# A change to a kernel

A Trainium2 kernel in raw Bass. Each change is traced through the code before it is run; then its result is given, and at the end why.

## The inputs

From the reference program:

~~~python
kernel_name = 'mk_xattn_ffn_d1_seqx_r4_23e59d'
~~~

The reference program's inputs, by name, type and shape:

~~~text
x: float32 [8, 256, 256]
ctx_768: float32 [8, 256, 192]
L0_xattn_Wq: float32 [256, 256]
L0_xattn_Wk: float32 [256, 192]
L0_xattn_Wv: float32 [256, 192]
L0_xattn_Wo: float32 [256, 256]
L0_xattn_bo: float32 [256]
L0_ffn_gw: float32 [256, 32]
L0_ffn_gb: float32 [32]
L0_ffn_w1: float32 [32, 256, 128]
L0_ffn_b1: float32 [32, 128]
L0_ffn_w3: float32 [32, 256, 128]
L0_ffn_b3: float32 [32, 128]
L0_ffn_w2: float32 [32, 128, 256]
L0_ffn_b2: float32 [32, 256]
L0_ffn_sw1: float32 [256, 256]
L0_ffn_sb1: float32 [256]
L0_ffn_sw3: float32 [256, 256]
L0_ffn_sb3: float32 [256]
L0_ffn_sw2: float32 [256, 256]
L0_ffn_sb2: float32 [256]
~~~

## The kernel

This version passes the check below. Parts that the changes do not touch are left out, as marked.

~~~python
from contextlib import ExitStack
import concourse.bass as bass
from concourse import mybir
F32 = mybir.dt.float32
F32R = mybir.dt.float32r
BF16 = mybir.dt.bfloat16
I32 = mybir.dt.int32
U16 = mybir.dt.uint16
U32 = mybir.dt.uint32
ALU = mybir.AluOpType
ACT = mybir.ActivationFunctionType
X = mybir.AxisListType.X
P = 128
BATCHES, LQ, D = 8, 256, 256
DKV = 192
HEADS, HD = 4, 64
TOKENS = BATCHES * LQ
TPB = LQ // P
TILES = TOKENS // P
KD = D // P
KC = DKV // 2
EXPERTS, INTER, TOPK = 32, 128, 4
# ... lines 23 to 26 left out
REGION = P + TOKENS
DISPATCH_ROWS = EXPERTS * REGION
ROW = D + 2 * EXPERTS
UNROLL = 6
HALF_STEP = UNROLL // 2
SLOT_TILES = -(-((TOKENS * TOPK + EXPERTS * (P - 1)) // P) // UNROLL) * UNROLL
LAST = SLOT_TILES // UNROLL - 1
LEAST = -(-(TOKENS * TOPK // P) // UNROLL) - 2
OUT_ROWS = TOKENS
# ... lines 36 to 44 stand in the diff
class Steps:
    def __init__(self, eng, sem):
        self.eng, self.sem, self.base, self.n, self.at = eng, sem, 0, 0, {}
    def body(self, base):
        self.base, self.n, self.at = base, 0, {}
    def did(self, ins, name):
        ins.then_inc(self.sem, 1)
        self.n += 1
        self.at[name] = self.n
    def count(self, name):
        return self.base + self.at[name]
    def need(self, name):
        self.eng.wait_ge(self.sem, self.count(name))
def spread(ap, axis, n):
    ap = ap.unsqueeze(axis)
    shape = list(ap.shape)
    shape[axis] = n
    return ap.to_broadcast(shape)
def product3(pe, y, stationary, moving, start, stop):
    for n, (w, x) in enumerate(((0, 0), (0, 1), (1, 0))):
        ins = pe.matmul(y, stationary[w], moving[x], start=start and n == 0, stop=stop and n == 2)
    return ins
def run_slots(eng, steps, slot, begin=lambda i, final=0: None):
    more, whole = steps
    assert LEAST * UNROLL >= 8
    begin(0)
    for u in range(-2, UNROLL):
        slot(0, u)
    with eng.Fori(1, LAST) as i:
        with eng.If(i < more + LEAST):
            begin(i)
            for u in range(UNROLL):
                slot(i, u)
    begin(more, UNROLL)
# ... lines 79 to 81 left out
    with eng.Else():
        for u in range(UNROLL + 3):
            slot(more, u, UNROLL)
def values(eng, regs, row, last):
    eng.load(regs, row)
    return [eng.snap(r, min_val=0, max_val=last) for r in regs]
def steps_of(eng, steps):
    return [eng.value_load(steps[0:1, n:n + 1], min_val=0, max_val=LAST - LEAST) for n in range(2)]
class TileExperts:
# ... lines 91 to 94 left out
    def move(self, to, of):
        self.eng.reg_mov(self.at[to], self.at[of])
        self.held[to] = self.eng.snap(self.at[to], min_val=0, max_val=WORD_MAX)
    def load(self, to, row):
        self.held[to], = values(self.eng, [self.at[to]], self.words[0:1, bass.ds(row, 1)], WORD_MAX)
# ... lines 100 to 109 left out
    def of(self, u, d):
        n = u + d
        return (self.held[n // UNROLL] >> (16 * (n % UNROLL // 3) + 5 * (n % 3))) & (EXPERTS - 1)
def lies(i, u, d, final):
    return not (isinstance(i, int) and i * UNROLL + u + d < 0) and not (final and u + d >= final)
def ring(i, u, d, final):
    past = LEAST if final else 0
    return i * UNROLL + (past * UNROLL + u + d), (u + d) % UNROLL, i + (past + (u + d) // UNROLL)
def build(nc, a, out):
    with ExitStack() as ctx:
        def sb(name, shape, dt=F32):
            return ctx.enter_context(nc.sbuf_tensor(name, shape, dt))
        places = {}
        def slab(name, size):
            room = sb(name, [P, size])
            places[name] = nc.sbuf_base - 4 * size
            return room
        def within(name, shape, place, first):
            return nc.alloc_sbuf_tensor_at(name, [P, *shape], F32R, offset=places[place] + 4 * first)
        def sem(name):
            return ctx.enter_context(nc.semaphore(name))
        dispatch = nc.dram_tensor("dispatch", [DISPATCH_ROWS + IDLE * P, ROW], F32, kind="Internal").ap()
        shares = nc.dram_tensor("shares", [SHARES + (EXPERTS + IDLE) * P, D], F32, kind="Internal").ap()
        W13 = KD * 2 * INTER
        EC = EXPERTS // BATCHES
# ... lines 135 to 141 stand in the diff
        sw13_low = sb("sw13_low", [P, KD, 2 * SHARED], F32R)
        sw2_high = sb("sw2_high", [P, KS, D], F32R)
        sw2_low = sb("sw2_low", [P, KS, D], F32R)
        sb13 = sb("sb13", [P, 2 * KS])
        b13 = sb("b13", [P, 2, EXPERTS])
        b2 = sb("b2", [EXPERTS + 1, D])
        gw = sb("gw", [P, KD, EXPERTS])
        gb = sb("gb", [P, EXPERTS])
        bo = slab("bo", D)
        bo_parts = sb("bo_parts", [P, D], BF16)
        part_rows = sb("part_rows", [P, P], BF16)
# ... lines 153 to 159 stand in the diff
        earlier = sb("earlier", [P, P], BF16)
        ones = sb("ones", [P, P], BF16)
        lower = sb("lower", [P, GROUPS, GROUPS])
        iota_e = sb("iota_e", [P, EXPERTS])
        region0 = sb("region0", [P, EXPERTS])
        iota_p = sb("iota_p", [P, 1])
        cw = sb("cw", [P, TILES, EXPERTS + 1])
        rstd1 = sb("rstd1", [P, TILES])
        nmr1 = sb("nmr1", [P, TILES])
        mv1 = sb("mv1", [P, TILES, 2])
        st1 = sb("st1", [P, TILES, 6])
        rsq = sb("rsq", [P, 2, TILES])
# ... lines 172 to 186 left out
        xn = part(TPB, D)
# ... lines 188 to 190 left out
        v_sb = part(2, 2, D)
        probs = part(TPB, HEADS, LQ)
        pT = part(TPB, 2, HEADS, P)
        att = part(TPB, D)
# ... lines 195 to 197 left out
        e_w13 = part(UNROLL, W13)
# ... lines 199 to 201 left out
        e_x = shared_in[:, 0:UNROLL * ROW].rearrange("p (r d) -> p r d", r=UNROLL)
        e_y = shared_in[:, UNROLL * ROW:UNROLL * (ROW + D)].rearrange("p (r d) -> p r d", r=UNROLL)
        E_X_CHUNKS = -(-UNROLL * ROW // (KD * LQ))
        work = slab("work", 4 * KD * D + 2 * TPB * ROW + KD * LQ)
# ... lines 206 to 215 left out
        e_meta = work[:, 2048:2048 + UNROLL]
        e_weight, e_index = e_x[:, :, D:D + EXPERTS], e_x[:, :, D + EXPERTS:ROW]
# ... lines 218 to 224 left out
        wk_high, wk_low, wv_high, wv_low = (within(n, [KD, D], "w", late0 + at) for n, at in
                                            (("wk_high", 2048), ("wk_low", 2560), ("wv_high", 3072), ("wv_low", 3584)))
        sw13 = w_slab[:, late0 + 4608:late0 + 5632].rearrange("p (k n) -> p k n", k=KD)
        sw2 = w_slab[:, late0 + 5632:late0 + 6144].rearrange("p (k n) -> p k n", k=KS)
# ... lines 229 to 251 left out
        beats = sb("beats", [P, TPB, GROUPS, GROUPS])
        ties = sb("ties", [P, TPB, GROUPS, GROUPS])
        grank = sb("grank", [P, TPB, GROUPS])
        keep = sb("keep", [P, TPB, GROUPS])
        keep1 = sb("keep1", [P, TPB, GROUPS])
# ... lines 257 to 263 stand in the diff
        base = sb("base", [P, EXPERTS])
        rowof = sb("rowof", [P, TPB, EXPERTS])
        row_now = sb("row_now", [P, TPB, TOPK])
        slot_now = sb("slot_now", [P, 2, TPB * TOPK], U32)
        cnt = nc.alloc_sbuf_tensor_at("cnt", [P, 3, PAD + EXPERTS], F32, offset=places["bo"])
        cnti = nc.alloc_sbuf_tensor_at("cnti", [P, EXPERTS], I32, offset=places["bo"] + 4 * 3 * (PAD + EXPERTS))
        cols = nc.alloc_sbuf_tensor_at("cols", [P, 4], F32, offset=places["bo"] + 4 * (3 * PAD + 4 * EXPERTS))
        table = nc.alloc_sbuf_tensor_at("table", [1, 2, P], I32, offset=places["picked"])
        packed = nc.alloc_sbuf_tensor_at("packed", [1, 2 * BODIES + 2], U16, offset=places["picked"])
# ... lines 273 to 278 stand in the diff
        psF = ctx.enter_context(nc.psum_tensor("psF", [P, 3, 512], F32))
        psG = ctx.enter_context(nc.psum_tensor("psG", [P, 512], F32))
        names = """x0_in x1_in xr_in wk_in wv_in wq_in wo_in gate_in bias_in shared_in w_in
            consts v_steps p_steps padding_ready
            norm1 xn_ready xnT_psum xnT_ready q_psum k_psum v_psum q_ready k_ready v_ready
            scores_psum nmax_ready probs_ready pT_psum pT_ready att_psum att_ready attT_psum
            attT_ready proj_psum bias_split x1_ready xn2_ready xn2T_psum xn2T_ready xn2T_kept
            gate_psum gate_max gate_exp groups_kept masked_ready chosen_ready rank_psum rank_taken slots_ready
            cw_kept steps_ready table_cols table_psum table_ready padding_in
# ... lines 288 to 291 left out
            meta_copied shares_landed y_summed out_done""".split()
        s = {n: sem(n) for n in names}
        scattered = sem("scattered")
        ctx_in = [sem(f"ctx_in{i}") for i in range(2)]
        top_ready = [sem(f"top_ready{j}") for j in range(TPB)]
        stats_ready = [sem(f"stats_ready{j}") for j in range(TPB)]
# ... lines 298 to 305 stand in the diff
        def shared_bank(c, m):
            if c == 0:
                return psS[:, 0, :] if m else psF[:, 0, :]
            return psS[:, 2 * (c % 2) + m, :]
        def hidden_bank(u):
            return psF[:, 0, 0:2 * P] if u % 3 == 2 else psS[:, 2 + u % 3, 0:2 * P]
        def y_bank(u):
            return psG[:, 0:D] if u % 3 == 0 else psF[:, u % 3, 0:D]
        def attT_bank(b):
            return psF[:, 2, :] if isinstance(b, int) and b == BATCHES - 1 else psF[:, 0, :]
        def proj_bank(b, j):
            last = isinstance(b, int) and b == BATCHES - 1
            return psF[:, 1 if j else 2 if last else 0, 0:D]
        block = ctx.enter_context(nc.Block())
        ds = bass.ds
        MID = (2, BATCHES - 2)
        @block.sync
        def _(sp):
            xv = a["x"].rearrange("(t p) d -> p t d", p=P)
            def context(b, par):
                sp.dma_start(ctx_now[0:KC, par], a["ctxT"][:, :, ds(b * LQ, LQ)]).then_inc(ctx_in[par], 16)
# ... lines 327 to 334 left out
            sp.dma_start(bo[:, :], a["bo"].partition_broadcast(P)).then_inc(s["bias_in"], 16)
# ... lines 336 to 343 left out
            def expert_weights(b):
                sp.dma_start(w[:, ds(b * EC, EC), :], a["w"][:, ds(b * EC, EC), :]).then_inc(s["w_in"], 16)
            fronts = dispatch[0:DISPATCH_ROWS].rearrange("(e r) d -> r e d", e=EXPERTS)[0:P]
            def expert_padding(b):
                sp.dma_start(fronts[:, ds(b * EC, EC), :], spread(padding[:, :], 1, EC)).then_inc(s["padding_in"], 16)
            sp.wait_ge(s["padding_ready"], 3)
            idle = dispatch[DISPATCH_ROWS:, :].rearrange("(i p) d -> p i d", p=P)
            sp.dma_start(idle[:, :, 0:D + EXPERTS], spread(padding[:, 0:D + EXPERTS], 1, IDLE)).then_inc(s["padding_in"], 16)
            sp.dma_start(idle[:, :, D + EXPERTS:ROW], idle_index[:, :, :]).then_inc(s["padding_in"], 16)
# ... lines 353 to 363 left out
            row_regs = [sp.alloc_register(f"row{r}") for r in range(UNROLL)]
            def load(i, past=0, first=0, last=UNROLL - 1):
                rows = values(sp, row_regs[first:last + 1], table[0:1, 1, ds(i * UNROLL + (past * UNROLL + first), last + 1 - first)], DISPATCH_ROWS + (IDLE - 1) * P)
                for r in range(first, last + 1):
                    if not isinstance(i, int):
                        sp.wait_ge(s["meta_copied"], i * UNROLL + (past * UNROLL + r - UNROLL + 1))
                    sp.dma_start(e_x[:, r, :], dispatch[ds(rows[r - first], P), :]).then_inc(rows_in[r], 16)
# ... lines 371 to 374 left out
            sp.wait_ge(scattered, 16 * TPB * TOPK * BATCHES)
# ... lines 376 to 378 left out
            sp.wait_ge(s["steps_ready"], 1)
            more, whole = steps_of(sp, steps)
            with sp.Fori(1, LAST) as i:
                with sp.If(i < more + LEAST):
                    load(i)
# ... lines 384 to 395 stand in the diff
                sp.wait_ge(s["y_summed"], g + 1)
                sp.dma_start(ov[:, t:t + n, :], x[:, t:t + n, :]).then_inc(s["out_done"], 16)
                t += n
            sp.wait_ge(s["out_done"], 16 * len(GROUPED))
        @block.gpsimd
        def _(pool):
            st = Steps(pool, s["p_steps"])
            st.did(pool.memset(ident[:, :], 0.0), "ident0")
# ... lines 404 to 406 left out
            pool.affine_select(out=ident[:, :], in_=ident[:, :], compare_op=ALU.not_equal, fill=1.0, base=0,
                               pattern=[[-1, P]], channel_multiplier=1).then_inc(s["consts"], 1)
            st.need("earlier1")
            pool.affine_select(out=earlier[:, :], in_=earlier[:, :], compare_op=ALU.is_gt, fill=0.0, base=0,
                               pattern=[[1, P]], channel_multiplier=-1).then_inc(s["consts"], 1)
            st.need("lower1")
            pool.affine_select(out=lower[:, :, :], in_=lower[:, :, :], compare_op=ALU.is_gt, fill=0.0, base=0,
                               pattern=[[1, GROUPS], [-1, GROUPS]], channel_multiplier=0).then_inc(s["consts"], 1)
            pool.memset(ones[:, :], 1.0).then_inc(s["consts"], 1)
            pool.memset(cw[:, :, EXPERTS:EXPERTS + 1], 1.0).then_inc(s["consts"], 1)
            st.did(pool.memset(packing[:, :], 0.0), "packing")
            for n in range(3):
                st.need("packing")
                st.did(pool.affine_select(out=packing[:, :], in_=packing[:, :], compare_op=ALU.not_equal, fill=float(EXPERTS ** n), base=-n,
                                          pattern=[[-3, 2 * BODIES + 2]], channel_multiplier=1), "packing")
            st.need("packing")
            def count(dst, pattern, base, step):
                return pool.iota(dst, pattern=pattern, base=base, channel_multiplier=step, allow_small_or_imprecise_dtypes=True)
# ... lines 425 to 438 stand in the diff
            pool.wait_ge(s["wkv_rounded"], 1)
            rest(wk_low[0:KC], wk[0:KC], wk_high[0:KC], "wkv_split")
            pool.wait_ge(s["wkv_rounded"], 2)
            rest(wv_low[0:KC], wv[0:KC], wv_high[0:KC], "wkv_split")
# ... lines 443 to 448 left out
            with nc.allow_low_precision("the three parts add up to bo exactly"):
                st.did(pool.tensor_copy(bo_parts[:, :], bo[:, :]), "high part")
                st.need("high part")
                st.did(pool.tensor_tensor(bo[:, :], bo[:, :], bo_parts[:, :], ALU.subtract), "rest")
                st.need("rest")
                st.did(pool.tensor_copy(bo_parts[32:64, :], bo[32:64, :]), "middle part")
                st.need("middle part")
                st.did(pool.tensor_copy(bo_parts[64:, :], bo[64:, :]), "middle part")
                st.need("middle part")
                st.did(pool.tensor_tensor(bo[64:, :], bo[64:, :], bo_parts[64:, :], ALU.subtract), "rest")
                st.need("rest")
                pool.tensor_copy(bo_parts[64:, :], bo[64:, :]).then_inc(s["bias_split"], 1)
# ... lines 461 to 467 left out
            def scatter(b, par, paced=()):
                last, nth, counts = 16 * TPB * TOPK * b, b + 1, [v for _, v in paced]
                if not isinstance(b, int):
                    last, nth, *counts = (pool.snap(pool.to_reg(v), min_val=1) for v in (last, nth, *counts))
# ... lines 472 to 474 left out
                for j in range(TPB):
                    for k in range(TOPK):
                        pair = j * TOPK // 2 + k // 2
                        if paced and pair >= 1 and k % 2 == 0:
                            wait_apart(pool, s[paced[pair - 1][0]], counts[pair - 1])
                        pool.indirect_dma_start(
                            dispatch, bass.IndirectOffsetOnAxis(ap=slot_now[:, par, j * TOPK + k:j * TOPK + k + 1], axis=0),
                            xn2[:, par, j, :], None).then_inc(scattered, 16)
                pool.tensor_copy(cw[:, ds(TPB * b, TPB), 0:EXPERTS], xn2[:, par, :, D:D + EXPERTS]).then_inc(s["cw_kept"], 1)
# ... lines 484 to 507 left out
            def nth_of(i, past=0):
                n = i + (past + 1)
                return n if isinstance(i, int) else pool.snap(pool.to_reg(n), min_val=1)
            def combine(u, nth, i=None, past=0):
                if i is not None:
                    ahead = i * UNROLL + (past * UNROLL + u + 2)
                    wait_apart(pool, s["ey_psum"], ahead if isinstance(i, int) else pool.snap(pool.to_reg(ahead), min_val=1))
                wait_apart(pool, ey_ready[u], nth)
                pool.indirect_dma_start(shares, bass.IndirectOffsetOnAxis(ap=e_number[:, u:u + 1], axis=0), e_y[:, u, :],
                                        None).then_inc(added[u], 16)
            def all_added(tiles):
                for r in range(UNROLL):
                    pool.wait_ge(added[r], more * 16 + 16 * (LEAST + (1 if r < tiles else 0)))
            for u in range(UNROLL):
                combine(u, nth_of(0), 0)
            pool.wait_ge(s["steps_ready"], 1)
            more, whole = steps_of(pool, steps)
            with pool.Fori(1, LAST) as i:
                with pool.If(i < more + LEAST):
                    nth = nth_of(i)
                    for u in range(UNROLL):
# ... lines 529 to 535 left out
            with pool.Else():
                for u in range(HALF_STEP, UNROLL - 1):
                    combine(u, nth, more, LEAST)
                combine(UNROLL - 1, nth)
                all_added(UNROLL)
            pool.memset(landed[:, :], 0.0).then_inc(s["shares_landed"], 1)
        @block.scalar
        def _(act):
            def norm(b):
                if not isinstance(b, int) or b >= 1:
                    act.wait_ge(s["xnT_psum"], b)
                for j in range(TPB):
                    ins = act.activation(xn[:, j, :], x[:, ds(TPB * b + j, 1), :].rearrange("p a d -> p (a d)"), ACT.Identity,
                                         scale=rstd1[:, ds(TPB * b + j, 1)], bias=nmr1[:, ds(TPB * b + j, 1)])
# ... lines 550 to 553 left out
            def q_out(b):
                act.wait_ge(s["q_psum"], b + 1)
                act.activation(qT, psF[:, 2, :].rearrange("p (k n) -> p k n", k=KD), ACT.Copy,
                               scale=float(HD) ** -0.5).then_inc(s["q_ready"], 1)
# ... lines 558 to 616 left out
            def norm2_keep(b):
                act.wait_ge(s["xn2T_ready"], b + 1)
                act.activation(xn2T_all[:, ds(b, 1), :, :].rearrange("p a k n -> p (a k) n"), xn2T, ACT.Copy).then_inc(s["xn2T_kept"], 1)
# ... lines 620 to 658 left out
            for c in range(BATCHES):
# ... lines 660 to 675 left out
                if c == 5:
                    act.wait_ge(s["table_psum"], 1)
                    act.activation(table[0:1, 1, :], psG[0:1, 0:P], ACT.Copy).then_inc(s["table_ready"], 1)
                    act.activation(packed[0:1, :], psG[0:1, P:P + 2 * BODIES + 2], ACT.Copy).then_inc(s["table_ready"], 1)
            tile_experts = TileExperts(act, packed[0:1, :].bitcast(I32), "act_word")
            def experts(i, u, final=0):
                if lies(i, u, 2, final):
                    t, _, _ = ring(i, u, 2, final)
                    act.wait_ge(s["exT_psum"], t + 1)
                    act.activation(e_xT[:, (u + 2) % 3], psS[:, u % 2, 0:D].rearrange("p (k q) -> p k q", k=KD), ACT.Copy).then_inc(s["exT_ready"], 1)
                if lies(i, u, -1, final):
                    t, r, n = ring(i, u, -1, final)
                    if not isinstance(n, int) or n >= 1:
                        act.wait_ge(added[r], n * 16)
# ... lines 690 to 692 left out
                if lies(i, u, 0, final):
                    t, _, _ = ring(i, u, 0, final)
                    act.wait_ge(s["eh_psum"], t + 1)
                    act.activation(e_g[:, u % 3, :], hidden_bank(u)[:, 0:P], ACT.Silu,
                                   bias=b13[:, 0, ds(tile_experts.of(u, 0), 1)]).then_inc(s["eg_ready"], 1)
            act.wait_ge(s["table_ready"], 2)
            act.wait_ge(s["w_in"], 16 * (BATCHES + 1))
            act.wait_ge(s["steps_ready"], 1)
            run_slots(act, steps_of(act, steps), experts, tile_experts.begin)
        @block.tensor
        def _(pe):
            def norm_T(b):
                pe.wait_ge(s["xn_ready"], b + 1)
                for j in range(TPB):
                    for k in range(KD):
                        ins = pe.transpose(psF[:, 2, k * LQ + j * P:k * LQ + (j + 1) * P], xn[:, j, k * P:(k + 1) * P], ident[:, :])
# ... lines 709 to 736 left out
            def proj_v(b, par):
                parts, split = context(b, par)
                for t in range(2):
                    y, rows = psF[:, 0, t * D:(t + 1) * D], slice(t * P, (t + 1) * P)
# ... lines 741 to 755 left out
            def probs_T(b, j):
                pe.wait_ge(s["probs_ready"], TPB * b + (j + 1))
                for t in range(2):
                    for hp in range(HEADS):
                        ins = pe.transpose(psS[:, 2 * j + t, hp * P:(hp + 1) * P], probs[:, j, hp, t * P:(t + 1) * P], ident[:, :])
# ... lines 761 to 774 left out
            def attend_T(b, front):
                for j in range(TPB):
# ... lines 777 to 779 left out
                    for k in range(KD):
                        ins = pe.transpose(attT_bank(b)[:, j * LQ + k * P:j * LQ + (k + 1) * P], att[:, j, k * P:(k + 1) * P], ident[:, :])
# ... lines 782 to 789 left out
            def norm2_T(b, par):
                if not isinstance(b, int) or b >= 1:
                    pe.wait_ge(s["rank_taken"], b + 1)
                for j in range(TPB):
                    pe.wait_ge(s["xn2_ready"], TPB * b + (j + 1))
                    for k in range(KD):
                        ins = pe.transpose(psG[:, k * LQ + j * P:k * LQ + (j + 1) * P], xn2[:, par, j, k * P:(k + 1) * P], ident[:, :])
# ... lines 797 to 804 left out
            def ranks(b):
                pe.wait_ge(s["chosen_ready"], b + 1)
                pe.matmul(psG[:, 0:32], earlier[:, :], chosen[:, 0, :], start=True, stop=True)
                pe.matmul(psG[:, 32:64], earlier[:, :], chosen[:, 1, :], start=True, stop=False)
                pe.matmul(psG[:, 32:64], ones[:, :], chosen[:, 0, :], start=False, stop=True)
# ... lines 810 to 818 stand in the diff
                        pe.wait_ge(s["xn2T_kept"], c + 1)
                    else:
                        pe.wait_ge(s["chunk_split"], c - WHOLE + 1)
                    if c >= 2:
                        pe.wait_ge(s["sh_ready"], KS * (c - 1))
# ... lines 824 to 833 left out
            def shared_down(c, par):
# ... lines 835 to 839 left out
                for j in range(TPB):
                    ins = pe.transpose(psF[0:EXPERTS + 1, 2, j * P:(j + 1) * P], cw_now[:, j, :], ident[:, :])
# ... lines 842 to 850 left out
                for j in range(TPB):
                    y = psF[:, c % 2, j * D:(j + 1) * D]
# ... lines 853 to 862 left out
            def step(b, par, front, front2, tail, tail2):
# ... lines 864 to 879 left out
                if tail:
                    norm2_T(b - 1, 1 - par)
                attend(b, 0, par, front)
                if tail:
# ... lines 884 to 899 left out
            pe.wait_ge(s["consts"], CONSTS - 4)
# ... lines 901 to 920 left out
            for c in range(BATCHES):
# ... lines 922 to 934 left out
                if c == 5:
                    pe.wait_ge(s["table_cols"], 2)
                    pe.matmul(psG[0:1, P:P + 2 * BODIES + 2], cols[:, 0:1], packing[:, :], start=True, stop=True)
                    pe.matmul(psG[0:1, 0:P], cols[:, 1:2], ident[:, :], start=True, stop=True).then_inc(s["table_psum"], 1)
            tile_experts = TileExperts(pe, packed[0:1, :].bitcast(I32), "pe_word")
            def experts(i, u, final=0):
# ... lines 941 to 948 left out
                if lies(i, u, 0, final):
                    t, _, _ = ring(i, u, 0, final)
# ... lines 951 to 960 left out
                if lies(i, u, -2, final):
                    t, _, _ = ring(i, u, -2, final)
                    pe.wait_ge(s["em_ready"], t + 1)
                    if lies(i, u, -5, final):
                        _, r, n = ring(i, u, -5, final)
                        pe.wait_ge(ey_ready[r], n + 1)
                    pe.matmul(y_bank(u + 1), e_mT[:, (u + 1) % 3, :],
                              w[:, ds(tile_experts.of(u, -2), 1), W13:].rearrange("p a n -> p (a n)"), start=True, stop=True).then_inc(s["ey_psum"], 1)
# ... lines 969 to 971 left out
            pe.wait_ge(s["steps_ready"], 1)
            run_slots(pe, steps_of(pe, steps), experts, tile_experts.begin)
        @block.vector
        def _(dve):
            st = Steps(dve, s["v_steps"])
# ... lines 977 to 981 left out
            def rest_of_context(b, par):
                dve.wait_ge(s["ctx_rounded"], b)
                dve.tensor_tensor(ctx_low[0:KC, par], ctx_now[0:KC, par], ctx_high[0:KC, par].bitcast(F32), ALU.subtract).then_inc(s["ctx_split"], 1)
            def rsqrt_var(n, var):
                st.did(dve.tensor_scalar(rsq[:, 0, 0:n], var, EPS, None, ALU.add), "var")
            def rsqrt_half(n):
                st.need("var")
                st.did(dve.tensor_scalar(rsq[:, 1, 0:n].bitcast(I32), rsq[:, 0, 0:n].bitcast(I32), 1, None, ALU.arith_shift_right), "half")
            def rsqrt_guess(n):
                st.need("half")
                y = rsq[:, 1, 0:n].bitcast(I32)
                st.did(dve.tensor_scalar(y, y, -1.0, float(RSQRT_MAGIC), ALU.mult, ALU.add), "root")
            def newton_wy(n, tmp):
                st.need("root")
                st.did(dve.tensor_tensor(tmp, rsq[:, 0, 0:n], rsq[:, 1, 0:n], ALU.mult), "wy")
            def newton_wyy(n, tmp):
                st.need("wy")
                st.did(dve.scalar_tensor_tensor(tmp, tmp, -0.5, rsq[:, 1, 0:n], ALU.mult, ALU.mult), "wyy")
            def newton_root(n, tmp, to=None):
                st.need("wyy")
                y = rsq[:, 1, 0:n]
                st.did(dve.scalar_tensor_tensor(y if to is None else to, tmp, 1.5, y, ALU.add, ALU.mult), "root")
# ... lines 1004 to 1007 left out
            for loaded, t0, t1 in (("x0_in", 0, TPB), ("x1_in", TPB, 2 * TPB), ("xr_in", 2 * TPB, TILES)):
# ... lines 1009 to 1018 left out
                n, tmp = t1 - t0, rstd1[:, t0:t1]
# ... lines 1020 to 1022 left out
                for r in range(3):
                    newton_wy(n, tmp)
                    newton_wyy(n, tmp)
                    newton_root(n, tmp, tmp if r == 2 else None)
                st.need("root")
                dve.scalar_tensor_tensor(nmr1[:, t0:t1], mv1[:, t0:t1, 0], -1.0, rstd1[:, t0:t1], ALU.mult, ALU.mult).then_inc(s["norm1"], 1)
# ... lines 1029 to 1033 left out
            dve.wait_ge(s["consts"], CONSTS - 4)
            dve.wait_ge(s["gate_in"], 32)
            dve.tensor_copy(base[:, :], region0[:, :]).then_inc(s["rank_taken"], 1)
            def by_group(z):
                return z[:, :, :].rearrange("p t (g c) -> p (t g) c", c=GSIZE)
            def gate_logits(b):
                dve.wait_ge(s["gate_psum"], b + 1)
                st.did(dve.tensor_tensor(logit[:, :, :], psG[:, 0:TPB * EXPERTS].rearrange("p (t e) -> p t e", t=TPB),
                                         spread(gb[:, :], 1, TPB), ALU.add), "logit")
                st.need("logit")
                dve.tensor_reduce(gmax[:, :], logit[:, :, :], X, ALU.max, negate=True).then_inc(s["gate_max"], 1)
            def route_groups(b):
# ... lines 1046 to 1048 left out
                st.did(dve.tensor_tensor(score[:, :, :], gexp[:, :, :], spread(gsum[:, :], 2, EXPERTS), ALU.mult), "score")
                st.need("score")
                sv = by_group(score)
                st.did(dve.tensor_tensor(hi2[:, :, :], sv[:, :, 0:2], sv[:, :, 2:4], ALU.max), "hi2")
                st.did(dve.tensor_tensor(lo2[:, :, :], sv[:, :, 0:2], sv[:, :, 2:4], ALU.min), "lo2")
# ... lines 1054 to 1061 left out
                st.did(dve.tensor_tensor(gscore[:, :, :].rearrange("p t g -> p (t g)"), first[:, :], secnd[:, :], ALU.add), "gscore")
            def route_keep(b):
                st.need("gscore")
                other, own = spread(gscore[:, :, :], 2, GROUPS), spread(gscore[:, :, :], 3, GROUPS)
                st.did(dve.tensor_tensor(ties[:, :, :, :], other, own, ALU.is_equal), "equal")
                st.did(dve.tensor_tensor(beats[:, :, :, :], other, own, ALU.is_gt), "beats")
                st.need("equal")
                st.did(dve.tensor_tensor(ties[:, :, :, :].rearrange("p t g h -> p t (g h)"), ties[:, :, :, :].rearrange("p t g h -> p t (g h)"),
                                         spread(lower[:, :, :].rearrange("p g h -> p (g h)"), 1, TPB), ALU.mult), "ties")
                st.need("ties")
                st.did(dve.tensor_tensor(beats[:, :, :, :], beats[:, :, :, :], ties[:, :, :, :], ALU.add), "ahead")
                st.need("ahead")
                st.did(dve.tensor_reduce(grank[:, :, :], beats[:, :, :, :], X, ALU.add), "grank")
                st.need("grank")
                st.did(dve.tensor_scalar(keep[:, :, :], grank[:, :, :], TOPG - 0.5, None, ALU.is_lt), "keep")
                dve.tensor_scalar(keep1[:, :, :], grank[:, :, :], TOPG - 0.5, 1.0, ALU.is_lt, ALU.subtract).then_inc(s["groups_kept"], 1)
            def route_mask(b):
                dve.wait_ge(s["groups_kept"], b + 1)
                st.did(dve.tensor_tensor(by_group(masked), by_group(score), spread(keep[:, :, :].rearrange("p t g -> p (t g)"), 2, GSIZE), ALU.mult), "kept")
            def route_others(b):
                st.need("kept")
                dve.tensor_tensor(by_group(masked), by_group(masked), spread(keep1[:, :, :].rearrange("p t g -> p (t g)"), 2, GSIZE),
                                  ALU.add).then_inc(s["masked_ready"], 1)
            def route_best(b):
                wait_apart(dve, s["masked_ready"], b + 1)
                for j in range(TPB):
                    dve.max(top[:, j, :], masked[:, j, :]).then_inc(top_ready[j], 1)
            def route_index(b):
                for j in range(TPB):
                    wait_apart(dve, top_ready[j], b + 1)
# ... lines 1092 to 1103 stand in the diff
                with nc.allow_low_precision("zeros and ones"):
                    ins = dve.tensor_reduce(chosen[:, :, :], onehot[:, :, :, :].rearrange("p t k e -> p t e k"), X, ALU.add)
                st.did(ins, "chosen")
            def route_weights(par):
                st.need("chosen")
                dve.tensor_tensor(xn2[:, par, :, D:D + EXPERTS], score[:, :, :], chosen[:, :, :], ALU.mult).then_inc(s["chosen_ready"], 1)
            def rank_rows(b):
                dve.wait_ge(s["rank_psum"], b + 1)
                dve.wait_ge(s["rank_taken"], b + 1)
                st.did(dve.tensor_tensor(rowof[:, :, :], psG[:, 0:TPB * EXPERTS].rearrange("p (t e) -> p t e", t=TPB),
                                         spread(base[:, :], 1, TPB), ALU.add), "rowof")
            def rank_base(par):
                st.need("rowof")
                st.did(dve.tensor_tensor(base[:, :], psG[:, 64:64 + EXPERTS], base[:, :], ALU.add), "base")
                dve.tensor_copy(xn2[:, par, :, D + EXPERTS:ROW],
                                psG[:, 128:128 + TPB * EXPERTS].rearrange("p (t e) -> p t e", t=TPB)).then_inc(s["rank_taken"], 1)
            def rank_pick(j):
                st.need("rowof")
                st.did(dve.tensor_tensor(picked[:, j], onehot[:, j], spread(rowof[:, j, :], 1, TOPK), ALU.mult), f"picked{j}")
            def rank_sum():
                st.need(f"picked{TPB - 1}")
                st.did(dve.tensor_reduce(row_now[:, :, :], picked[:, :, :, :], X, ALU.add), "rows")
# ... lines 1126 to 1131 left out
            def attend_take(b, j):
                st.need("prcp")
                dve.wait_ge(s["att_psum"], TPB * b + (j + 1))
                dve.tensor_tensor(att[:, j, :].rearrange("p (h l d) -> p l h d", l=2, d=HD),
                                  psF[:, 2 - j, 0:D].rearrange("p (h l d) -> p l h d", l=2, d=HD),
                                  spread(prcp[:, j, :].rearrange("p (l h) -> p l h", l=2), 3, HD), ALU.mult).then_inc(s["att_ready"], 1)
            def rows_of(b, j):
                return x[:, ds(TPB * b + j, 1), :].rearrange("p a d -> p (a d)")
            def residual(b, j):
                dve.wait_ge(s["proj_psum"], TPB * b + (j + 1))
                dve.tensor_tensor(rows_of(b, j), proj_bank(b, j), rows_of(b, j), ALU.add).then_inc(s["x1_ready"], 1)
            def norm2(b, par, tail):
                n, tmp = TPB, rstd2[:, :]
                nth = b + 1 if isinstance(b, int) else dve.snap(dve.to_reg(b + 1), min_val=1)
                residual(b, 0)
                if tail:
# ... lines 1148 to 1153 left out
                if tail:
# ... lines 1155 to 1159 left out
                if tail:
                    route_best(b - 1)
                st.need("aggr")
                rsqrt_var(n, mv2[:, :, 1])
                if tail:
                    route_index(b - 1)
                rsqrt_half(n)
# ... lines 1167 to 1176 stand in the diff
                newton_wy(n, tmp)
                newton_wyy(n, tmp)
                if tail:
                    route_weights(1 - par)
                newton_root(n, tmp)
                newton_wy(n, tmp)
                newton_wyy(n, tmp)
                newton_root(n, tmp, rstd2[:, :])
                st.need("root")
                if not isinstance(b, int) or b >= 2:
                    dve.wait_ge(scattered, 16 * TPB * TOPK * (b - 1))
                    dve.wait_ge(s["cw_kept"], b - 1)
                for j in range(TPB):
                    dve.tensor_scalar(xn2[:, par, j, 0:D], rows_of(b, j), mv2[:, j, 0:1], rstd2[:, j:j + 1], ALU.subtract,
                                      ALU.mult).then_inc(s["xn2_ready"], 1)
                if tail:
# ... lines 1193 to 1198 left out
            def shared_hidden(c):
                for m in range(KS):
                    dve.wait_ge(s["sh_silu"], KS * c + (m + 1))
                    dve.scalar_tensor_tensor(hs[:, c % 2, m, :], shared_bank(c, m)[:, LQ:2 * LQ], sb13[:, KS + m:KS + m + 1], hs[:, c % 2, m, :],
                                             ALU.add, ALU.mult).then_inc(s["sh_ready"], 1)
            def split_hidden(c):
# ... lines 1205 to 1207 left out
                dve.tensor_tensor(hs_low[c % 2][:, :, :], hs[:, c % 2], hs_high[c % 2][:, :, :].bitcast(F32), ALU.subtract).then_inc(s["hs_split"], 1)
            def shared_add(c):
                dve.wait_ge(s["sh_out_psum"], c + 1)
                xt = x[:, TPB * c:TPB * c + TPB, :]
                dve.tensor_tensor(xt, psF[:, c % 2, :].rearrange("p (t d) -> p t d", t=TPB), xt, ALU.add).then_inc(s["sh_added"], 1)
            def step(b, par, front, front2, tail, tail2):
                if tail:
# ... lines 1215 to 1217 left out
                if tail:
                    gate_logits(b - 1)
                if tail:
                    route_groups(b - 1)
                attend_take(b, 1)
                if tail:
# ... lines 1224 to 1238 left out
            with dve.Fori(0, (MID[1] - MID[0]) // 2) as i:
                for u in range(2):
                    st.body(start + (i * (2 * STEP_COUNT) + u * STEP_COUNT))
                    step(2 * i + (MID[0] + u), u, True, True, True, True)
                    assert st.n == STEP_COUNT, st.n
            st.body(start + (MID[1] - MID[0]) * STEP_COUNT)
# ... lines 1245 to 1254 left out
            shared_hidden(3)
            split_hidden(3)
            route_mask(last)
            route_others(last)
# ... lines 1259 to 1264 stand in the diff
            shared_add(2)
            shared_hidden(4)
            split_hidden(4)
            rank_rows(last)
# ... lines 1269 to 1278 left out
            st.did(dve.scalar_tensor_tensor(cnti[:, :], base[:, :], float(P - 1), region0[:, :], ALU.add, ALU.subtract), "tokens")
            st.need("tokens")
            st.did(dve.tensor_scalar(cnti[:, :], cnti[:, :], P.bit_length() - 1, None, ALU.arith_shift_right), "tiles")
            st.need("tiles")
            st.need("cnt0")
            st.did(dve.tensor_copy(cnt[:, 0, PAD:], cnti[:, :]), "prefix0")
            k, cur, n = 1, 0, 0
            while k < EXPERTS:
                st.need(f"prefix{n}")
                n += 1
                st.did(dve.tensor_tensor(cnt[:, 1 - cur, PAD:], cnt[:, cur, PAD:], cnt[:, cur, PAD - k:PAD + EXPERTS - k], ALU.add), f"prefix{n}")
                k, cur = 2 * k, 1 - cur
            ends, other, expert, idle_row = cnt[:, cur, PAD:], cnt[:, 1 - cur, PAD:], cols[:, 2:3], cols[:, 3:4]
            tile0 = cnt[:, 2, PAD:]
            st.need(f"prefix{n}")
            st.did(dve.tensor_scalar(begun[:, :], iota_e[0:1, 2 * (LEAST + 1):2 * (LAST + 1)], float(HALF_STEP), ends[0:1, EXPERTS - 1:EXPERTS], ALU.mult, ALU.is_lt), "begun")
            st.did(dve.tensor_scalar(other, ends, iota_p[:, 0:1], None, ALU.is_le), "before")
            st.need("begun")
            st.did(dve.tensor_reduce(begun_sums[:, :], begun[:, :].rearrange("p (i h) -> p h i", h=2), X, ALU.add), "begun sums")
            st.did(dve.scalar_tensor_tensor(tile0, ends, -float(P), base[:, :], ALU.mult, ALU.add), "tile0")
# ... lines 1299 to 1306 stand in the diff
            st.did(dve.tensor_scalar(cnt[:, 1 - cur, PAD - 1:PAD], expert, EXPERTS - 0.5, idle_row, ALU.is_gt, ALU.mult), "idle")
            dve.tensor_scalar(cols[:, 0:1], expert, EXPERTS - 1.0, None, ALU.min).then_inc(s["table_cols"], 1)
            st.need("own")
            st.did(dve.tensor_tensor(other, other, tile0, ALU.mult), "tile0 of own")
            st.need("tile0 of own")
            st.need("idle")
            st.did(dve.tensor_reduce(cnt[:, 2, 0:1], cnt[:, 1 - cur, PAD - 1:], X, ALU.add), "begin")
            st.need("begin")
            dve.scalar_tensor_tensor(cols[:, 1:2], iota_p[:, 0:1], float(P), cnt[:, 2, 0:1], ALU.mult, ALU.add).then_inc(s["table_cols"], 1)
# ... lines 1316 to 1320 left out
            tile_experts = TileExperts(dve, packed[0:1, :].bitcast(I32), "dve_word", True)
            def experts(i, u, final=0):
# ... lines 1323 to 1325 left out
                if lies(i, u, -1, final):
                    t, _, _ = ring(i, u, -1, final)
# ... lines 1328 to 1330 left out
                    dve.scalar_tensor_tensor(e_mT[:, (u + 2) % 3, :], hidden_bank(u + 2)[:, P:2 * P], b13[:, 1, ds(tile_experts.of(u, -1), 1)],
                                             e_g[:, (u + 2) % 3, :], ALU.add, ALU.mult).then_inc(s["em_ready"], 1)
                if lies(i, u, 2, final):
                    dve.tensor_copy(e_w13[:, (u + 2) % UNROLL, :], w[:, ds(tile_experts.of(u, 2), 1), 0:W13].rearrange("p a n -> p (a n)")).then_inc(s["ew_ready"], 1)
                if lies(i, u, -3, final):
                    t, r, n = ring(i, u, -3, final)
                    dve.wait_ge(s["ey_psum"], t + 1)
                    dve.wait_ge(s["meta_copied"], t + 1)
                    dve.tensor_scalar(e_y[:, r, :], y_bank(u), e_meta[:, r:r + 1], None,
                                      ALU.mult).then_inc(ey_ready[r], 1)
            dve.wait_ge(s["table_ready"], 2)
# ... lines 1342 to 1357 stand in the diff
def kernel(**inputs):
    import numpy as np
    import concourse.bacc as bacc
    from concourse import mybir as mb
    from concourse.bass_utils import run_bass_kernel_spmd
# ... lines 1363 to 1366 left out
    laid = {
        "x": g["x"].reshape(TOKENS, D),
        "ctxT": _halves(g["ctx_768"].reshape(TOKENS, DKV).T),
        "wq": _halves(t["Wq"].T), "wk": _halves(t["Wk"].T), "wv": _halves(t["Wv"].T), "wo": _halves(t["Wo"].T),
        "bo": t["bo"], "gw": _halves(f["gw"]), "gb": f["gb"],
# ... lines 1372 to 1382 left out
    out = nc.dram_tensor("out", [OUT_ROWS, D], F32, kind="ExternalOutput").ap()
    build(nc, aps, out)
    r = run_bass_kernel_spmd(nc, [{f"in_{n}": v for n, v in laid.items()}], core_ids=[0])
    return r.results[0]["out"][:TOKENS].reshape(_OUT)
~~~

## The check

Each version is built for the chip and then run in the instruction-level simulator with its race detector on. The run must end, and the outputs must be finite and agree with the reference within bounds. A version can fail by a data race, a semaphore race, a deadlock, NaN or inf, wrong values, a read of memory that it has not written, or a refusal by the build. The simulator fills memory that was never written with NaN and refuses most reads of bytes that still belong to an earlier tile.

## Change 1, to the kernel above

~~~diff
--- before.py
+++ after.py
@@ -36,9 +36,12 @@
 SHARES = TOPK * TOKENS
 IDLE = HALF_STEP - 1
 GROUPED = (2, 2, 2, 2, 2, 2, 2, 1, 1)
+HALVES = 2
+HALF = TILES // HALVES
+SIXTH = 10923
 PAD = EXPERTS // 2
 WHOLE = 3
-STEP_COUNT = 41
+STEP_COUNT = 42
 BODIES = SLOT_TILES // UNROLL
 WORD_MAX = 0x7FFF7FFF
 RSQRT_MAGIC = 0x5F3759DF
@@ -135,7 +138,7 @@
         WALL = W13 + D
         w_slab = slab("w", EXPERTS * WALL)
         w = w_slab[:, :].rearrange("p (e n) -> p e n", e=EXPERTS)
-        y_all = w_slab[:, 0:TILES * TOPK * D].rearrange("p (t n) -> p t n", t=TILES)
+        y_all = w_slab[:, 0:TOPK * TILES * D].rearrange("p (k t n) -> p k t n", k=TOPK, t=TILES)
         x = sb("x", [P, TILES, D])
         xn2T_all = sb("xn2T_all", [P, BATCHES, KD, LQ])
         sw13_high = sb("sw13_high", [P, KD, 2 * SHARED], F32R)
@@ -153,7 +156,7 @@
         PARTS = (0, 32, 64)
         ident = sb("ident", [P, P])
         padding = sb("padding", [P, ROW])
-        token4 = sb("token4", [P, TILES])
+        token = sb("token", [P, TILES])
         landed = sb("landed", [1, 1])
         idle_index = sb("idle_index", [P, IDLE, EXPERTS])
         numbered = sb("numbered", [P, TOPK - 1, P], BF16)
@@ -257,7 +260,7 @@
         masked = sb("masked", [P, TPB, EXPERTS])
         top = sb("top", [P, TPB, 8])
         topi = sb("topi", [P, TPB, 8], U32)
-        topf = sb("topf", [P, TPB, TOPK])
+        topf = sb("topf", [P, TPB, 8])
         onehot = sb("onehot", [P, TPB, TOPK, EXPERTS], BF16)
         picked = slab("picked", TPB * TOPK * EXPERTS)[:, :].rearrange("p (t k e) -> p t k e", t=TPB, k=TOPK)
         chosen = sb("chosen", [P, TPB, EXPERTS], BF16)
@@ -273,6 +276,9 @@
         begun = nc.alloc_sbuf_tensor_at("begun", [1, 2 * (LAST - LEAST)], F32, offset=places["bo"] + 4 * (3 * PAD + 4 * EXPERTS) + 32)
         begun_sums = sb("begun_sums", [1, 2])
         steps = sb("steps", [1, 2], I32)
+        share_tiles = nc.alloc_sbuf_tensor_at("share_tiles", [1, TOPK - 1, UNROLL], F32, offset=places["bo"] + 4 * (3 * PAD + 4 * EXPERTS) + 96)
+        sixths = nc.alloc_sbuf_tensor_at("sixths", [1, TOPK - 1, UNROLL], I32, offset=places["bo"] + 4 * (3 * PAD + 4 * EXPERTS) + 192)
+        share_landed = nc.alloc_sbuf_tensor_at("share_landed", [1, (TOPK - 1) * UNROLL], I32, offset=places["picked"] + 256)
         packing = sb("packing", [P, 2 * BODIES + 2])
         e_number = nc.alloc_sbuf_tensor_at("e_number", [P, UNROLL], U32, offset=places["work"] + 4 * (2048 + 8))
         psS = ctx.enter_context(nc.psum_tensor("psS", [P, 4, 512], F32))
@@ -298,8 +304,9 @@
         rows_in = [sem(f"rows_in{r}") for r in range(UNROLL)]
         ey_ready = [sem(f"ey_ready{r}") for r in range(UNROLL)]
         added = [sem(f"added{r}") for r in range(UNROLL)]
+        plane_in = [[sem(f"plane_in{k}_{h}") for h in range(HALVES)] for k in range(TOPK - 1)]
         shares_in = [sem(f"shares_in{g}") for g in range(len(GROUPED))]
-        CONSTS = 16
+        CONSTS = 17
         def wait_apart(eng, semaphore, value):
             eng.wait_ge(s["consts"], 1)
             eng.wait_ge(semaphore, value)
@@ -384,12 +391,19 @@
             load(more, LEAST, 0, HALF_STEP - 1)
             with sp.If(whole >= more):
                 load(more, LEAST, HALF_STEP, UNROLL - 1)
+            sv = shares[0:SHARES, :].rearrange("(k t p) d -> k p t d", p=P, k=TOPK)
+            ov = out.rearrange("(t p) d -> p t d", p=P)
+            sp.wait_ge(s["steps_ready"], 2)
+            for k in range(TOPK - 1):
+                counts = [sp.value_load(share_landed[0:1, n:n + 1], min_val=1, max_val=16 * BODIES) for n in range(k * UNROLL, (k + 1) * UNROLL)]
+                for r in range(UNROLL):
+                    sp.wait_ge(added[r], counts[r])
+                for h in range(HALVES):
+                    sp.dma_start(y_all[:, k, h * HALF:(h + 1) * HALF, :], sv[k][:, h * HALF:(h + 1) * HALF, :]).then_inc(plane_in[k][h], 16)
             sp.wait_ge(s["shares_landed"], 1)
-            sv = shares[0:SHARES, :].rearrange("(t p k) d -> p t (k d)", p=P, k=TOPK)
-            ov = out.rearrange("(t p) d -> p t d", p=P)
             t = 0
             for g, n in enumerate(GROUPED):
-                sp.dma_start(y_all[:, t:t + n, :], sv[:, t:t + n, :]).then_inc(shares_in[g], 16)
+                sp.dma_start(y_all[:, TOPK - 1, t:t + n, :], sv[TOPK - 1][:, t:t + n, :]).then_inc(shares_in[g], 16)
                 t += n
             t = 0
             for g, n in enumerate(GROUPED):
@@ -425,14 +439,15 @@
             count(iota_e[:, :], [[1, EXPERTS]], 0, 0).then_inc(s["consts"], 1)
             count(region0[:, :], [[REGION, EXPERTS]], P, 0).then_inc(s["consts"], 1)
             count(iota_p[:, :], [[0, 1]], 0, 1).then_inc(s["consts"], 1)
-            count(token4[:, :], [[TOPK * P, TILES]], 0, TOPK).then_inc(s["consts"], 1)
+            count(token[:, :], [[P, TILES]], 0, 1).then_inc(s["consts"], 1)
+            pool.memset(topf[:, :, TOPK:], -1.0).then_inc(s["consts"], 1)
             pool.memset(padding[:, 0:D + EXPERTS], 0.0).then_inc(s["padding_ready"], 1)
             count(padding[:, D + EXPERTS:ROW], [[P, EXPERTS]], SHARES, 1).then_inc(s["padding_ready"], 1)
             count(idle_index[:, :, :], [[P, IDLE], [0, EXPERTS]], SHARES + EXPERTS * P, 1).then_inc(s["padding_ready"], 1)
             st.did(pool.memset(numbered[:, :, :], 0.0), "numbered0")
             st.need("numbered0")
-            for k in range(1, TOPK):
-                pool.affine_select(out=numbered[:, k - 1, :], in_=numbered[:, k - 1, :], compare_op=ALU.not_equal, fill=float(k), base=0,
+            for k in range(TOPK - 1):
+                pool.affine_select(out=numbered[:, k, :], in_=numbered[:, k, :], compare_op=ALU.not_equal, fill=float((TOPK - 1 - k) * TOKENS), base=0,
                                    pattern=[[-1, P]], channel_multiplier=1).then_inc(s["consts"], 1)
             def rest(low, whole, high, done):
                 pool.tensor_tensor(low, whole, high.bitcast(F32), ALU.subtract).then_inc(s[done], 1)
@@ -810,9 +825,9 @@
                 pe.matmul(psG[:, 64:96], ones[:, :], chosen[:, 0, :], start=True, stop=False)
                 pe.matmul(psG[:, 64:96], ones[:, :], chosen[:, 1, :], start=False, stop=True)
                 index = psG[:, 128:128 + TPB * EXPERTS]
-                for k in range(1, TOPK):
-                    pe.matmul(index, numbered[:, k - 1, :], onehot[:, :, k, :], start=(k == 1), stop=False)
-                pe.matmul(index, ident[:, :], spread(token4[:, ds(TPB * b, TPB)], 2, EXPERTS), start=False, stop=True).then_inc(s["rank_psum"], 1)
+                for k in range(TOPK - 1):
+                    pe.matmul(index, numbered[:, k, :], onehot[:, :, k, :], start=(k == 0), stop=False)
+                pe.matmul(index, ident[:, :], spread(token[:, ds(TPB * b, TPB)], 2, EXPERTS), start=False, stop=True).then_inc(s["rank_psum"], 1)
             def shared_up(c, m):
                 if m == 0:
                     if c < WHOLE:
@@ -1092,12 +1107,16 @@
                     st.did(dve.max_index(topi[:, j, :], top[:, j, :], masked[:, j, :]), f"topi{j}")
             def route_number():
                 st.need(f"topi{TPB - 1}")
-                st.did(dve.tensor_copy(topf[:, :, :], topi[:, :, 0:TOPK]), "topf")
+                st.did(dve.tensor_copy(topf[:, :, 0:TOPK], topi[:, :, 0:TOPK]), "topf")
+            def route_sort():
+                for j in range(TPB):
+                    ins = dve.max(top[:, j, :], topf[:, j, :])
+                st.did(ins, "sorted")
             def route_onehot():
-                st.need("topf")
+                st.need("sorted")
                 with nc.allow_low_precision("zeros and ones"):
-                    ins = dve.tensor_tensor(onehot[:, :, :, :].rearrange("p t k e -> p (t k) e"), spread(iota_e[:, :], 1, TPB * TOPK),
-                                            spread(topf[:, :, :].rearrange("p t k -> p (t k)"), 2, EXPERTS), ALU.is_equal)
+                    ins = dve.tensor_tensor(onehot[:, :, :, :], spread(spread(iota_e[:, :], 1, TOPK), 1, TPB),
+                                            spread(top[:, :, 0:TOPK], 3, EXPERTS), ALU.is_equal)
                 st.did(ins, "onehot")
             def route_chosen():
                 st.need("onehot")
@@ -1167,10 +1186,14 @@
                 if tail:
                     route_number()
                 rsqrt_guess(n)
+                if tail:
+                    st.need("topf")
                 newton_wy(n, tmp)
                 if tail:
+                    route_sort()
+                newton_wyy(n, tmp)
+                if tail:
                     route_onehot()
-                newton_wyy(n, tmp)
                 newton_root(n, tmp)
                 if tail:
                     route_chosen()
@@ -1259,6 +1282,8 @@
             route_best(last)
             route_index(last)
             route_number()
+            st.need("topf")
+            route_sort()
             route_onehot()
             route_chosen()
             route_weights(1)
@@ -1299,8 +1324,13 @@
             st.did(dve.tensor_scalar(idle_row, ends[:, EXPERTS - 1:EXPERTS], -float(P), float(DISPATCH_ROWS), ALU.mult, ALU.add), "idle row")
             st.need("before")
             st.did(dve.tensor_reduce(expert, other, X, ALU.add), "expert")
+            st.did(dve.tensor_tensor(share_tiles[:, :, :], spread(ends[0:1, EXPERTS - TOPK:EXPERTS - 1], 2, UNROLL), spread(iota_e[0:1, 0:UNROLL], 1, TOPK - 1), ALU.subtract), "share tiles")
             st.need("begun sums")
             dve.tensor_copy(steps[:, :], begun_sums[:, :]).then_inc(s["steps_ready"], 1)
+            st.need("share tiles")
+            st.did(dve.tensor_scalar(sixths[:, :, :], share_tiles[:, :, :], float(UNROLL - 1), float(SIXTH), ALU.add, ALU.mult), "sixths")
+            st.need("sixths")
+            dve.tensor_scalar(share_landed[:, :].rearrange("p (k r) -> p k r", k=TOPK - 1), sixths[:, :, :], 16, 4, ALU.arith_shift_right, ALU.logical_shift_left).then_inc(s["steps_ready"], 1)
             st.need("expert")
             st.did(dve.tensor_scalar(other, iota_e[:, :], expert, None, ALU.is_equal), "own")
             st.need("idle row")
@@ -1342,16 +1372,20 @@
             dve.wait_ge(s["w_in"], 16 * (BATCHES + 1))
             dve.wait_ge(s["steps_ready"], 1)
             run_slots(dve, steps_of(dve, steps), experts, tile_experts.begin)
+            for k in range(TOPK - 1):
+                for h in range(HALVES):
+                    xt = x[:, h * HALF:(h + 1) * HALF, :]
+                    dve.wait_ge(plane_in[k][h], 16)
+                    if k:
+                        st.need(f"plane{k - 1} {h}")
+                    st.did(dve.tensor_tensor(xt, y_all[:, k, h * HALF:(h + 1) * HALF, :], xt, ALU.add), f"plane{k} {h}")
+            st.need(f"plane{TOPK - 2} {HALVES - 1}")
             t = 0
             for g, n in enumerate(GROUPED):
-                y, xt = y_all[:, t:t + n, :], x[:, t:t + n, :]
+                xt = x[:, t:t + n, :]
+                dve.wait_ge(shares_in[g], 16)
+                dve.tensor_tensor(xt, y_all[:, TOPK - 1, t:t + n, :], xt, ALU.add).then_inc(s["y_summed"], 1)
                 t += n
-                dve.wait_ge(shares_in[g], 16)
-                st.did(dve.tensor_tensor(y[:, :, 0:2 * D], y[:, :, 0:2 * D], y[:, :, 2 * D:4 * D], ALU.add), f"pairs{g}")
-                st.need(f"pairs{g}")
-                st.did(dve.tensor_tensor(y[:, :, 0:D], y[:, :, 0:D], y[:, :, D:2 * D], ALU.add), f"sums{g}")
-                st.need(f"sums{g}")
-                dve.tensor_tensor(xt, y[:, :, 0:D], xt, ALU.add).then_inc(s["y_summed"], 1)
 _OUT = (BATCHES, LQ, D)
 def _halves(w):
     return w.reshape(2, w.shape[0] // 2, -1).transpose(1, 0, 2)
~~~

### Trace

1. The diff, hunk by hunk.
- Constants: HALVES=2, HALF=8, SIXTH=10923, STEP_COUNT 41 to 42.
- `y_all` becomes [P, k, t, n] over the weight slab `w`.
- `token4` becomes `token`. `topf` widens from 4 to 8 per token tile.
- `share_tiles` and `sixths` go into the `bo` room; `share_landed` goes into the `picked` room.
- Six `plane_in` semaphores; CONSTS 16 to 17.
- Sync queue: waits on `added[r]`, then six plane loads, then plane 3 by group.
- Pool: `token` iota, a memset of `topf` columns 4 to 7, new `numbered` fills.
- TensorE: the index matmuls run over k=0..2.
- VectorE: `route_sort`, a new onehot operand, the share counts, and the final adds by plane.

2. Numbering. `dve.max` over `topf[:, j, :]` gives eight values in descending order: four expert ids, then four -1. So k=0 is the largest id and takes `(TOPK - 1 - k) * TOKENS` = 6144, k=1 takes 4096, k=2 takes 2048, k=3 takes 0. Those are exact in bf16. `token` is p + 128t. A share row is plane*2048 + token, with plane 0 for the smallest id. The loads view `shares` as "(k t p) d", the same layout, and every plane row is written exactly once. The set of rows scattered into `dispatch` does not depend on the order of k. Numbering agrees.

3. Are the -1 columns there before the first read? `pool.memset(topf[:, :, TOPK:], -1.0)` raises consts. Seen before the end of `numbered`: ident, earlier, lower, ones, cw, iota_e, region0, iota_p, token, topf, which is ten, plus three, thirteen. `dve.wait_ge(s["consts"], CONSTS - 4)` is 13. The old figures, 9+3=12=16-4, match too. The later copy writes only `0:TOPK`, so the -1 values survive every batch.

4. The sort's neighbours. `top` is read by `max_index`; `route_number` needs topi1 before it copies, and the sort comes later, behind `st.need("topf")`. In `norm2` that wait sits after `rsqrt_guess`, whereas "topf" was counted in `route_number` just before, in the same body. `route_sort` counts only j=1. The VectorE queue is strict FIFO, and the Trainium skill's page on VectorE says its drain alone does not make a read-after-write safe. Here, though, `st.need("sorted")` waits on the completion of the second max, ahead of which the first lies in the same queue. One more `did` per step makes 42, as the assertion wants. In the tail after the loop the same calls stand, with the wait in front.

5. Is the onehot operand legal? Shapes are [P,2,4,32] throughout: `top` has steps 8, 1, 0; iota has 0, 0, 1. `route_keep` already gives a tensor_tensor three free dims with zero steps that cannot merge. Inputs are SBUF from partition 0, so no cross-quadrant pair arises.

6. The counts. `ends` is an inclusive prefix of tiles. `ends[0:1, 28:31]` are experts 28, 29, 30. The smallest of four distinct ids is at most 28, the next at most 29, the third at most 30, so plane k is complete once those tiles landed. Ring r holds floor((T-r+5)/6) tiles below T. With T=60: r=0 gives 65*10923=709995, shifted by 16 gives 10; r=5 gives 60*10923=655380, shifted gives 10. With T=61, r=0: 66*10923=720918, gives 11, correct. 6*10923=65538, so at n up to 100 the excess never crosses an integer. Products stay under 2^24, so fp32 is exact. The shift left by 4 gives 16 per tile. BODIES is 16 and T is at most 95, so the bound of 256 holds. A count of 0 would need fewer than six tiles through expert 28 out of at least 64; ordinary routing does not do that.

7. Aliases. `bo` room is 1024 bytes: cnt 0..576, cnti to 704, cols to 720, begun 736..784, share_tiles 800..872, sixths 896..968. Disjoint and inside. `picked` is 1024 bytes: packed 0..68, share_landed 256..328, table row 1 at 512..1024. Table row 0 is not used in any printed line. The earlier `picked` reads are VectorE's own, before. Each new step (`share tiles`, `sixths`) has its need, and `prefix{n}` was needed before `ends` is read.

8. `steps_ready` now reaches 2. Both increments come from VectorE in order, so the waits for 1 can be met only by the `steps` copy, and the sync queue's wait for 2 follows `share_landed`.

9. Do the plane loads overwrite weights still wanted? Expert e lies at floats 768e. Plane 0 covers 0..4096, experts 0 to 5; plane 1 covers 5 to 10; plane 2 covers 10 to 15. When the counts for plane 0 are met, all tiles through expert 28 have landed, and later tiles use 29 to 31, idle ones included through `ALU.min` with 31. The reads of the old weights are ordered: TensorE's y matmul raises `ey_psum`, VectorE waits for it and raises `ey_ready`, the pool waits for that before its DMA, whose completion raises `added[r]`, which the sync queue waits on. VectorE's `e_w13` copies precede that on its own queue. Plane 3 waits on `shares_landed`.

10. Can a partial increment of a later DMA fill an `added[r]` wait? The skill's DMA page warns of two DMAs in flight on one semaphore. `act.wait_ge(added[r], n * 16)` stands before the copying of that slot's metadata, and VectorE waits on `meta_copied` t+1 before writing `e_y[r]`. What raises `meta_copied` is in left-out lines; with that pairing only one DMA per ring is in flight.

11. Reading plane k of `shares` while later tiles still scatter: those tiles write rows of higher planes for their tokens or rows from SHARES on. Could a tile of expert 30 write plane 0? Only if 30 were the smallest of four ids, which is impossible. The bytes are disjoint.

12. Does the sync queue block anyone? All `load` calls precede its new waits, and no other DMA on it is owed to the slots. No cycle.

13. Final adds. Plane k waits on `plane_in[k][h]` and on `plane{k-1} {h}`; the last need, plane2 1, covers both halves. Then each group waits on `shares_in[g]`, and `y_summed` counts per group as the output wait expects. Six semaphores more and 32 bytes more SBUF are small. Eighteen value loads on the sync queue use registers; the Trainium skill does not say how many there are.

14. Weighing: no fault found. The riskiest access is the plane load into live weight space, closed by `sp.wait_ge(added[r], counts[r])` with counts taken from `ends[28:31]`. What remains is register supply and how the detector treats the scatter. The forecast is a pass.

Verdict before the run: it passes the check (chance of passing: 85 in 100).

### Result

The version passed the check. It also gave the right result on a Trainium2 chip.

## Why change 1 passed

A near version failed with a data race:

~~~text
RaceCondition: Single-core race (core 0)
WRITE(share_tiles_71) without proper synchronization with prior op READ(begun_70) which is DVE instruction #613, but this WRITE is only synchronized with DVE instructions through #612.
Prior Instruction I-5263 : DVE TensorReduce wait:S[v_steps]>=417 out=[dt.float32@begun_sums_set:[[2, 1], [1, 2]]] in=[dt.float32@begun_70_set:[[12, 1], [1, 2], [2, 6]]] op=AluOpType.add axis=AxisListType.X  update:S[v_steps]++1
[cut]
~~~

From that version to this one:

~~~diff
--- before.py
+++ after.py
@@ -277,6 +277,6 @@
         begun_sums = sb("begun_sums", [1, 2])
         steps = sb("steps", [1, 2], I32)
-        share_tiles = nc.alloc_sbuf_tensor_at("share_tiles", [1, TOPK - 1, UNROLL], F32, offset=places["bo"] + 4 * (3 * PAD + 4 * EXPERTS) + 64)
-        sixths = nc.alloc_sbuf_tensor_at("sixths", [1, TOPK - 1, UNROLL], I32, offset=places["bo"] + 4 * (3 * PAD + 4 * EXPERTS) + 160)
+        share_tiles = nc.alloc_sbuf_tensor_at("share_tiles", [1, TOPK - 1, UNROLL], F32, offset=places["bo"] + 4 * (3 * PAD + 4 * EXPERTS) + 96)
+        sixths = nc.alloc_sbuf_tensor_at("sixths", [1, TOPK - 1, UNROLL], I32, offset=places["bo"] + 4 * (3 * PAD + 4 * EXPERTS) + 192)
         share_landed = nc.alloc_sbuf_tensor_at("share_landed", [1, (TOPK - 1) * UNROLL], I32, offset=places["picked"] + 256)
         packing = sb("packing", [P, 2 * BODIES + 2])
~~~

The easiest place to break is scratch space in the `bo` room. `begun` starts at 704 + 32 = 736 and holds 2 * (15 - 9) = 12 floats, so it ends at 784. `share_tiles` at `+ 96` covers 800 to 872 and `sixths` at `+ 192` covers 896 to 968, inside the room's 1024 bytes. Nothing overlaps.

That spacing matters because of the issue order. The `"share tiles"` subtract is issued after the `"begun sums"` reduce that reads `begun`, but `st.need("begun sums")` comes only after the subtract.

In the near version `share_tiles` stood at `+ 64`, bytes 768 to 840, over the last 16 bytes of `begun`. The message names exactly that pair: the write to `share_tiles_71` against the `begun_70` reduce, instruction #613, with the writer synchronized only through #612. The rule, from the message, is that a VectorE write over an earlier VectorE read needs a wait or an explicit drain covering that read. The two offsets are all that changed.

The early plane loads hold by code: ids are sorted, so plane k is complete once the tiles through expert 28 + k landed. The sync queue waits on `added[r]` for those counts, and planes 0 to 2 cover only the weights of experts 0 to 15.

The trace in hindsight. Step 7 decided the case: it set `begun` at 736..784 against `share_tiles` at 800..872 and found them disjoint, which is what the near version lacked. It did not say that no wait separates the `begun` reduce from the new write, so the offsets alone carry it.



Step 6 closed a zero count with "ordinary routing does not do that"; the code gives more: three experts hold at most 48 of at least 64 tiles, leaving at least 16. Step 10 rested on left-out lines for what raises `meta_copied`. The pass settles step 13's doubt over registers for the build, and step 14's over the detector and the scatter.

To carry over. When a change places new scratch by hand-written byte offsets in a room that other tensors share, add up each neighbour's start and end, and check whether a wait covers the last read of any bytes that meet, even on the same VectorE queue.
